# A change to a kernel

A Trainium2 kernel in Tile. Each change is traced through the code before it is run; then its result is given, and at the end why.

## The inputs

The reference program's inputs, by name, type and shape:

~~~text
x: float32 [64, 128, 512]
cond_1024: float32 [64, 512]
L0_cond_Wz: float32 [1024, 512]
L0_cond_bz: float32 [512]
L0_cond_Wr: float32 [1024, 512]
L0_cond_br: float32 [512]
L0_cond_Wh: float32 [1024, 512]
L0_cond_bh: float32 [512]
L0_cond_Wp: float32 [512, 512]
L0_cond_bp: float32 [512]
~~~

## The kernel

This version passes the check below.

~~~python
from contextlib import ExitStack
import concourse.bass as bass
import concourse.tile as tile
from concourse import mybir
from concourse.bass import ts
from concourse.masks import make_identity
from concourse._compat import with_exitstack
F32 = mybir.dt.float32
BF16 = mybir.dt.bfloat16
U16 = mybir.dt.uint16
AF = mybir.ActivationFunctionType
PSUM = bass.MemoryType.PSUM
@with_exitstack
def kernel_body(
    ctx: ExitStack,
    tc: tile.TileContext,
    x: bass.AP,
    h0: bass.AP,
    Wz: bass.AP,
    bz: bass.AP,
    Wr: bass.AP,
    br: bass.AP,
    Wh: bass.AP,
    bh: bass.AP,
    Wp: bass.AP,
    bp: bass.AP,
    out: bass.AP,
):
    nc = tc.nc
    B, T, D = x.shape
    H = h0.shape[1]
    P = 128
    S = 2
    N = H // S
    C = N // P
    K = D // P
    Q4 = 4
    CHUNK = 4
    FIRST = 2
    R, Z, H_ = range(3)
    assert B * S == P and D == H and T % 8 == 0
    const = ctx.enter_context(tc.tile_pool(name="const", bufs=1))
    xrp = ctx.enter_context(tc.tile_pool(name="xr", bufs=2))
    one = ctx.enter_context(tc.tile_pool(name="one", bufs=1))
    xtp = ctx.enter_context(tc.tile_pool(name="xt", bufs=2))
    mbp = ctx.enter_context(tc.tile_pool(name="mb", bufs=3))
    two = ctx.enter_context(tc.tile_pool(name="two", bufs=2))
    ps_c = ctx.enter_context(tc.tile_pool(name="ps_c", bufs=1, space=PSUM))
    ps_tr = ctx.enter_context(tc.tile_pool(name="ps_tr", bufs=2, space=PSUM))
    ctx.enter_context(tc.manual_schedule())
    ident = const.tile([P, P], F32, name="ident")
    make_identity(nc, ident)
    ones = const.tile([1, B], F32, name="ones")
    nc.gpsimd.memset(ones, 1.0)
    ident16 = const.tile([P, P], BF16, name="ident16")
    nc.vector.tensor_copy(ident16, ident)
    wx = const.tile([P, K, 3, H], F32, name="wx")
    wh = [const.tile([P, K, H], F32, name=f"wh_{i}") for i in range(3)]
    wp = const.tile([P, K, H], F32, name="wp")
    tw = {n: const.tile([P, S, S, 3, P], F32, name=f"tw_{n}") for n in (2, 3, 4)}
    tt = const.tile([P, 7, 3, S, 3, P // 2], F32, name="tt")
    gates_in = (Wr, Wz, Wh)
    bias_row = tt.rearrange("p a b c d e -> p (a b c d e)")[0:1, : 4 * H].rearrange(
        "p (i n) -> p i n", i=4
    )
    def load_x(tile_, t0, n, j=0):
        for s in range(S):
            nc.sync.dma_start(
                out=tile_[s * B : (s + 1) * B, j : j + n, :], in_=x[:, t0 : t0 + n, ts(s, N)]
            )
    def load_w(wt, w, k0, k1, eng):
        eng.dma_start(
            out=wt[:, k0:k1, :],
            in_=w[k0 * P : k1 * P, :].rearrange("(k p) n -> p k n", p=P),
        )
    xr = {}
    def new_xr(g):
        xr[g] = xrp.tile([P, Q4, N], F32, tag="xr", name=f"xr_{g}")
    for i, b in enumerate((br, bh, bz, bp)):
        nc.scalar.dma_start(out=bias_row[:, i, :], in_=b.rearrange("(o n) -> o n", o=1))
    h_init = two.tile([P, N], F32, tag="h", name="h_init")
    new_xr(0)
    load_x(xr[0], 0, 2)
    for i in range(3):
        for k in (0, 2):
            load_w(wx[:, :, i, :], gates_in[i], k, k + 2, nc.sync if k == 0 else nc.scalar)
        if i == 0:
            for s in range(S):
                nc.scalar.dma_start(out=h_init[s * B : (s + 1) * B, :], in_=h0[:, ts(s, N)])
    for i in range(3):
        for k in (0, 2):
            load_w(wh[i], gates_in[i][D:, :], k, k + 2, nc.sync)
        if i == 0:
            load_x(xr[0], 2, 2, 2)
    dummy = const.tile([1, 1], F32, name="dummy")
    nc.scalar.activation(dummy, ones[:, 0:1], AF.Sigmoid)
    new_xr(1)
    load_x(xr[1], 4, 4)
    early = {}
    for g in (2, 3):
        early[g] = mbp.tile([P, 2, 2, 3, P], F32, tag="mb", name=f"early_{g}").rearrange(
            "p a b c d -> p (a b c d)"
        )[:, : Q4 * N].rearrange("p (t n) -> p t n", t=Q4)
    load_x(early[2], 8, 4)
    load_w(wp, Wp, 0, 4, nc.sync)
    load_x(early[3], 12, 4)
    rc = ps_c.tile([P, 2, N], F32, name="rc")
    zp = ps_c.tile([P, 2, N], F32, name="zp")
    slots = (rc[:, 0, :], zp[:, 0, :], rc[:, 1, :])
    slot_p = zp[:, 1, :]
    scratch = [ps_c.tile([P, 2 * N], F32, name=f"scratch_{n}") for n in "qrax"]
    q_ps, r_ps, a_ps, x_ps = (
        s[:, : 6 * P // 2].rearrange("p (m g u) -> p m g u", m=2, g=3) for s in scratch
    )
    bias = const.tile([P, C, 4, P], F32, name="bias")
    def cut(ps):
        return ps.rearrange("p (c n) -> p c n", c=C)
    for a, ps in enumerate((rc, zp)):
        for s in range(S):
            nc.tensor.matmul(
                ps[s * B : (s + 1) * B, :, :],
                lhsT=ones,
                rhs=bias_row[:, 2 * a : 2 * a + 2, ts(s, N)],
                start=True,
                stop=True,
            )
    for i, ps in ((R, slots[R]), (H_, slots[H_]), (Z, slots[Z]), (3, slot_p)):
        nc.vector.tensor_copy(bias[:, :, i, :], cut(ps))
    bias0 = bias[:, 0, 0:3, :]
    bias_d = const.tile([P, 3, P], F32, name="bias_d")
    nc.gpsimd.tensor_sub(bias_d, bias[:, 1, 0:3, :], bias0)
    def products(ps, lhs, rhs, start=False):
        for s in range(S):
            nc.tensor.matmul(
                ps[s * B : (s + 1) * B],
                lhsT=lhs,
                rhs=rhs(s),
                start=start,
                stop=True,
                skip_group_check=True,
            )
    def product(ps, lT, w, k, start=False):
        s0, c0 = divmod(k, C)
        products(ps, lT[:, c0, ts(s0, B)], lambda s: w[:, k, ts(s, N)], start)
    ORDER = [s * C + c for c in range(C) for s in range(S)]
    def copy(eng, dst, src):
        (eng.copy if eng is nc.scalar else eng.tensor_copy)(dst, src)
    def turn(src, dst, c, name, eng):
        pt = ps_tr.tile([P, 2, P], BF16, tag="tr", name=f"{name}_ps{c}")
        for s in range(S):
            words = src[:, c * P + s * B : c * P + (s + 1) * B].bitcast(BF16)
            for w in range(2):
                nc.tensor.transpose(
                    pt[s * B : (s + 1) * B, w, :],
                    words.rearrange("p (n w) -> p w n", w=2)[:, w, :],
                    ident16,
                )
        copy(
            eng,
            dst[:, c, :].bitcast(U16).rearrange("p (n w) -> p n w", w=2),
            pt.bitcast(U16).rearrange("p w n -> p n w"),
        )
    def new_T(tag, name):
        return two.tile([P, C, P], F32, tag=tag, name=name)
    xT = {}
    xs = {}
    xw = {}
    xv = {}
    def new_xT(g):
        if g not in xT:
            xT[g] = xtp.tile([P, Q4, C, P], F32, tag="xT", name=f"xT_{g}")
    def turn_x(t, eng=nc.vector):
        g, i = divmod(t, Q4)
        new_xT(g)
        src = xr[g] if g < 2 else early[g]
        for c in range(C):
            turn(src[:, i, :], xT[g][:, i], c, f"xT_{t}", eng)
    def load_xs(g):
        if g * Q4 < T:
            xs[g] = one.tile([P, Q4, N], F32, tag="xs", name=f"xs_{g}")
            load_x(xs[g], g * Q4, Q4)
    def words_x(g, i):
        if g * Q4 >= T:
            return
        if g not in xw:
            xw[g] = one.tile([P, Q4, 2, N], U16, tag="xw", name=f"xw_{g}")
        nc.gpsimd.tensor_copy(
            xw[g][:, i], xs[g][:, i, :].bitcast(U16).rearrange("p (n w) -> p w n", w=2)
        )
    def planes_x(g):
        if g * Q4 >= T:
            return
        xv[g] = one.tile([P, Q4, 2, C, P], U16, tag="xv", name=f"xv_{g}")
        nc.sync.dma_start_transpose(
            out=xv[g].rearrange("p t w c n -> p (t w c) n"),
            in_=xw[g].rearrange("p t w n -> p (t w n)"),
        )
    def join_x(g, i):
        if g * Q4 >= T:
            return
        new_xT(g)
        nc.scalar.copy(
            xT[g][:, i].bitcast(U16).rearrange("p c (n w) -> p w c n", w=2), xv[g][:, i]
        )
    def outer(kb, nb, ka):
        return wx[:, ka * C + kb, :, :].rearrange("p g (s n u) -> p n s g u", s=S, n=C)[:, nb]
    OPERAND = {
        1: lambda ka: outer(0, 0, ka),
        2: lambda ka: outer(1, 0, ka),
        3: lambda ka: outer(1, 1, ka),
        4: lambda ka: tw[4][:, ka],
        5: lambda ka: outer(0, 1, ka),
        6: lambda ka: tw[2][:, ka],
        7: lambda ka: tw[3][:, ka],
    }
    def inner(i, ka, na):
        return OPERAND[i](ka)[:, :, :, ts(na, P // 2)]
    def factor(i, j):
        return {
            1: lambda: inner(i, 0, 0),
            2: lambda: inner(i, 1, 0),
            3: lambda: inner(i, 1, 1),
            4: lambda: tt[:, i - 1, 2],
            5: lambda: inner(i, 0, 1),
            6: lambda: tt[:, i - 1, 0],
            7: lambda: tt[:, i - 1, 1],
        }[j]()
    def sum_outer():
        for ka in range(S):
            nc.vector.tensor_sub(tw[3][:, ka], outer(1, 1, ka), outer(0, 1, ka))
            nc.vector.tensor_add(tw[2][:, ka], tw[3][:, ka], outer(0, 0, ka))
            nc.vector.tensor_sub(tw[4][:, ka], outer(1, 0, ka), tw[2][:, ka])
    def sum_outer_1():
        for ka in range(S):
            nc.vector.tensor_sub(outer(0, 1, ka), outer(0, 1, ka), outer(0, 0, ka))
    def sum_inner(i, eng):
        eng.tensor_sub(tt[:, i - 1, 1], inner(i, 1, 1), inner(i, 0, 1))
        eng.tensor_add(tt[:, i - 1, 0], tt[:, i - 1, 1], inner(i, 0, 0))
        eng.tensor_sub(tt[:, i - 1, 2], inner(i, 1, 0), tt[:, i - 1, 0])
    def sum_inner_1(i, eng):
        eng.tensor_sub(inner(i, 0, 1), inner(i, 0, 1), inner(i, 0, 0))
    sx = {}
    def four(dst, top, low):
        half = B
        left, right = (lambda v: v[..., :half]), (lambda v: v[..., half:])
        nc.gpsimd.tensor_add(dst[0], left(low), right(low))
        nc.gpsimd.tensor_sub(dst[1], dst[0], left(top))
        nc.gpsimd.tensor_sub(dst[2], left(top), left(low))
        nc.gpsimd.tensor_sub(dst[3], right(top), dst[1])
    def sum_raw12(g):
        v = xT[g]
        sx[g, 12] = one.tile([P, 4, C, B], F32, tag="s12r", name=f"s12r_{g}")
        four([sx[g, 12][:, n] for n in range(4)], v[:, 0], v[:, 1])
    def sum_raw4(g):
        v = xT[g]
        sx[g, 4] = one.tile([P, 4, B], F32, tag="s4r", name=f"s4r_{g}")
        four([sx[g, 4][:, n] for n in range(4)], v[:, 2, 1], v[:, 3, 1])
    def sum_s12(g):
        v = xT[g]
        o = sx[g, "o12"] = one.tile([P, 2, 2, P], F32, tag="o12", name=f"o12_{g}")
        nc.gpsimd.tensor_add(o[:, 0], v[:, 2:4, 0, :], v[:, 2:4, 1, :])
        nc.gpsimd.tensor_sub(o[:, 1], o[:, 0], v[:, 0:2, 0, :])
        s = sx[g, 56] = one.tile([P, 4, 2, B], F32, tag="s56", name=f"s56_{g}")
        four([s[:, n] for n in range(4)], o[:, :, 0], o[:, :, 1])
    def sum_s34(g):
        v = xT[g]
        o = sx[g, "o34"] = one.tile([P, 2, 2, P], F32, tag="o34", name=f"o34_{g}")
        nc.gpsimd.tensor_sub(o[:, 0], v[:, 0:2, 0, :], v[:, 2:4, 0, :])
        nc.gpsimd.tensor_sub(o[:, 1], v[:, 0:2, 1, :], sx[g, "o12"][:, 1])
        s = sx[g, 73] = one.tile([P, 4, 2, B], F32, tag="s73", name=f"s73_{g}")
        four([s[:, n] for n in range(4)], o[:, :, 0], o[:, :, 1])
    def lhs(g, i, j):
        if i in (1, 2):
            rows, s = (xT[g][:, 0, i - 1], xT[g][:, 1, i - 1]), lambda n: sx[g, 12][:, n, i - 1]
        elif i == 4:
            rows, s = (xT[g][:, 2, 1], xT[g][:, 3, 1]), lambda n: sx[g, 4][:, n]
        else:
            key, tab, n0 = {
                5: ("o12", 56, 0), 6: ("o12", 56, 1), 7: ("o34", 73, 0), 3: ("o34", 73, 1)
            }[i]
            o = sx[g, key][:, n0]
            rows, s = (o[:, 0], o[:, 1]), lambda n: sx[g, tab][:, n, n0]
        if j in (1, 2):
            return rows[0][:, ts(j - 1, B)]
        if j == 4:
            return rows[1][:, ts(1, B)]
        return s({5: 0, 6: 1, 7: 2, 3: 3}[j])
    cp = {}
    G = {}
    def new_cp(q):
        if q not in cp:
            cp[q] = one.tile([P, C, 2, 3, P], F32, tag=f"cp{q % 2}", name=f"cp_{q}")
            for b in range(2):
                G[2 * q + b] = cp[q][:, :, b]
    def seed(i, t):
        if t < T:
            nc.scalar.copy(cut(slots[i]), G[t][:, :, i, :])
    queue = []
    pending = []
    def fill(n):
        for _ in range(min(n, len(queue))):
            unit, end = queue.pop(0)
            unit()
            if end is not None:
                pending.append(end)
    def read_out():
        while pending:
            pending.pop(0)()
    def plain(t):
        first, second = scratch[:2] if t % 2 == 0 else scratch[2:]
        regions = (first[:, :N], first[:, N:], second[:, :N])
        g, i = divmod(t, Q4)
        def end():
            new_cp(t // 2)
            nc.vector.tensor_add(
                G[t][:, :, 0:2, :],
                first.rearrange("p (g c n) -> p c g n", g=2, c=C),
                bias[:, :, 0:2, :],
            )
            nc.vector.tensor_add(G[t][:, :, 2, :], cut(second[:, :N]), bias[:, :, 2, :])
        units = [
            lambda e=e, k=k: product(
                regions[e], xT[g][:, i], wx[:, :, e, :], k, k == ORDER[0] and e != Z
            )
            for e in range(3)
            for k in ORDER
        ]
        return [(u, None) for u in units[:-1]] + [(units[-1], end)]
    MB = {}
    def batch(n, ms):
        def region(ps, m):
            return ps[:, m].rearrange("p g u -> p (g u)")
        def unit(ps, m, j, start):
            g, i = ms[m]
            products(
                region(ps, m), lhs(g, i, j), lambda s: factor(i, j)[:, s], start and m == 0
            )
        def units(ps, j, start):
            return [lambda m=m: unit(ps, m, j, start) for m in range(2)]
        def blocks():
            return MB[n].rearrange("p m b g (a u) -> p m b a g u", a=2)
        def end_1():
            MB[n] = mbp.tile([P, 2, 2, 3, P], F32, tag="mb", name=f"mb_{ms[0][0]}_{ms[0][1]}")
            for m, (g, i) in enumerate(ms):
                M[g, i] = MB[n][:, m]
            T2[n] = one.tile([P, 2, 3, P // 2], F32, tag="cx", name=f"cx_{ms[0][0]}_{ms[0][1]}")
            q1 = one.tile([P, 2, 3, P // 2], F32, tag="cq", name=f"cq_{ms[0][0]}_{ms[0][1]}")
            nc.scalar.copy(T2[n], x_ps)
            nc.scalar.copy(q1, q_ps)
            nc.vector.tensor_add(T2[n], r_ps, T2[n])
            nc.vector.tensor_add(blocks()[:, :, 0, 0], a_ps, q1)
        def end_2():
            q2 = one.tile([P, 2, 3, P // 2], F32, tag="cq", name=f"cq2_{ms[0][0]}_{ms[0][1]}")
            nc.scalar.copy(q2, q_ps)
            nc.vector.tensor_add(blocks()[:, :, 0, 1], r_ps, q2)
            nc.vector.tensor_add(blocks()[:, :, 1, 0], x_ps, q2)
            nc.vector.tensor_add(blocks()[:, :, 1, 1], T2[n], q2)
        free = units(a_ps, 2, True)
        one_ = units(q_ps, 1, True) + units(r_ps, 5, True) + units(x_ps, 7, True)
        two_ = units(x_ps, 4, False) + units(q_ps, 6, False) + units(r_ps, 3, False)
        seq = [(u, None) for u in free + one_ + two_]
        seq[7] = (seq[7][0], end_1)
        seq[13] = (seq[13][0], end_2)
        return seq
    M = {}
    T2 = {}
    def batches(g):
        if g * Q4 >= T:
            return []
        ms = [(g, i) for i in (1, 2, 6, 5, 7, 3, 4)] + [(g + 1, i) for i in (1, 6, 2, 5, 3, 7, 4)]
        return sum((batch((g, n), ms[2 * n : 2 * n + 2]) for n in range(7)), [])
    def flat(v):
        return v.rearrange("p b g u -> p (b g u)")
    def add(dst, a, b):
        nc.gpsimd.tensor_add(dst, a, b)
    def with_bias(g, i, v):
        m = M[g, i].rearrange("p b g u -> p b (g u)")
        nc.gpsimd.tensor_add(
            m, m, v.rearrange("p g u -> p (g u)").unsqueeze(1).to_broadcast([P, 2, 3 * P])
        )
    def c_block(g, a, nb):
        new_cp(2 * g + a)
        return flat(cp[2 * g + a][:, nb])
    def m_(g, i):
        return flat(M[g, i])
    def outer_1(g):
        with_bias(g, 1, bias0)
    def outer_c11(g):
        add(c_block(g, 0, 0), m_(g, 1), m_(g, 2))
    def outer_u1(g):
        add(m_(g, 6), m_(g, 6), m_(g, 1))
    def outer_5(g):
        with_bias(g, 5, bias_d)
        add(c_block(g, 0, 1), m_(g, 6), m_(g, 5))
    def outer_c12(g):
        add(c_block(g, 0, 1), c_block(g, 0, 1), m_(g, 3))
    def outer_u2(g):
        add(m_(g, 7), m_(g, 7), m_(g, 6))
    def outer_c22(g):
        add(c_block(g, 1, 1), m_(g, 7), m_(g, 5))
    def outer_c21(g):
        add(c_block(g, 1, 0), m_(g, 7), m_(g, 4))
    PLACES = (
        (6, 8, 6), (2, 6), (6, 6), (2, 6), (6, 8, 6), (2, 6), (2, 6), (6, 8),
    )
    turn_x(0)
    turn_x(1)
    h = h_init
    hT = new_T("hT", "hT_init")
    first = [
        [lambda e=e, k=k: product(slots[e], xT[0][:, 0], wx[:, :, e, :], k) for k in ORDER]
        for e in range(3)
    ]
    second = plain(1)
    for e in range(3):
        queue.extend(second[4 * e : 4 * e + 4])
        for n in range(4):
            first[e][n]()
            fill(1)
        if e == 0:
            for c in range(C):
                turn(h, hT, c, "hT_init", nc.vector)
    read_out()
    sum_outer()
    for i in (1, 2, 3, 6, 7, 4):
        sum_inner(i, nc.gpsimd)
        if i > 3:
            sum_inner_1(i, nc.gpsimd)
    for t in range(T):
        g, j = divmod(t, Q4)
        prop = j == CHUNK - 1 and t < T - 1
        last = t == T - 1
        pair, u = divmod(t - 3, 8)
        even, odd = FIRST + 2 * pair, FIRST + 2 * pair + 1
        here = pair >= 0 and even * Q4 < T
        places = PLACES[u]
        if t < 3:
            queue.extend(plain(2 * t + 2) + plain(2 * t + 3))
            places = (12, 12)
        elif t == 3:
            queue.extend(batches(FIRST))
            places = (8, 8, 6)
        elif u == 7:
            queue.extend(batches(even + 2))
        for k in ORDER:
            product(slots[R], hT, wh[R], k)
        if t == 0:
            turn_x(2)
            turn_x(3)
        elif t == 1:
            turn_x(6)
            turn_x(7)
        elif t == 2:
            turn_x(10)
            turn_x(11)
        elif t in (3, 4):
            turn_x(2 * t + 6)
            turn_x(2 * t + 7)
        read_out()
        if u == 0 and pair >= 1:
            outer_u2(odd - 2)
        if t == 3:
            for i in (1, 2, 3):
                sum_inner_1(i, nc.vector)
        r = two.tile([P, N], F32, tag="r", name=f"r_{t}")
        rh = two.tile([P, N], F32, tag="rh", name=f"rh_{t}")
        for c in range(C):
            nc.scalar.activation(r[:, ts(c, P)], slots[R][:, ts(c, P)], AF.Sigmoid)
            nc.vector.tensor_mul(rh[:, ts(c, P)], r[:, ts(c, P)], h[:, ts(c, P)])
        seed(R, t + 1)
        for k in ORDER[: 2 if last else K]:
            product(slots[Z], hT, wh[Z], k)
        rhT = new_T("rhT", f"rhT_{t}")
        for c in range(C):
            turn(rh, rhT, c, f"rhT_{t}", nc.vector)
        if last:
            for k in ORDER[2:]:
                product(slots[Z], hT, wh[Z], k)
        z = two.tile([P, N], F32, tag="z", name=f"z_{t}")
        keep = two.tile([P, N], F32, tag="keep", name=f"keep_{t}")
        nc.scalar.activation(z, slots[Z], AF.Sigmoid)
        nc.scalar.activation(keep, slots[Z], AF.Sigmoid, scale=-1.0)
        nc.vector.tensor_mul(keep, keep, h)
        seed(Z, t + 1)
        if prop:
            nc.scalar.copy(cut(slot_p), bias[:, :, 3, :])
        if last:
            nc.gpsimd.tensor_add(xr[g][:, j, :], xr[g][:, j, :], keep)
        fill(places[0])
        for k in ORDER:
            product(slots[H_], rhT, wh[H_], k)
        read_out()
        if pair >= 0:
            for n in range(2):
                if u in (5, 6):
                    join_x(even + 2, 2 * (u - 5) + n)
                elif u in (1, 3) and pair >= 1:
                    join_x(odd, u - 1 + n)
        cand = two.tile([P, N], F32, tag="cand", name=f"cand_{t}")
        h_new = two.tile([P, N], F32, tag="h", name=f"h_{t}")
        for c in range(C):
            nc.scalar.activation(cand[:, ts(c, P)], slots[H_][:, ts(c, P)], AF.Tanh)
            nc.vector.tensor_mul(cand[:, ts(c, P)], cand[:, ts(c, P)], z[:, ts(c, P)])
            if last:
                o = xr[g][:, j, ts(c, P)]
                nc.vector.tensor_add(o, o, cand[:, ts(c, P)])
                continue
            nc.vector.tensor_add(h_new[:, ts(c, P)], cand[:, ts(c, P)], keep[:, ts(c, P)])
        seed(H_, t + 1)
        fill(places[1] - 3 if places[1] > 6 else 4)
        h = h_new
        if not last:
            hT = new_T("hT", f"hT_{t}")
            turn(h, hT, 0, f"hT_{t}", nc.vector)
            fill(1)
            turn(h, hT, 1, f"hT_{t}", nc.scalar)
        fill(2 if places[1] > 6 else 1)
        if t == 2:
            sum_outer_1()
        if t == 3:
            sum_inner(5, nc.vector)
            sum_inner_1(5, nc.vector)
        if prop:
            for k in ORDER:
                product(slot_p, hT, wp, k)
            read_out()
            h = two.tile([P, N], F32, tag="hprop", name=f"hprop_{t}")
            for c in range(C):
                nc.scalar.activation(h[:, ts(c, P)], slot_p[:, ts(c, P)], AF.Tanh)
            fill(places[2] - 2)
            hT = new_T("hT", f"hpT_{t}")
            for c in range(C):
                turn(h, hT, c, f"hpT_{t}", (nc.vector, nc.scalar)[c])
            fill(2)
        if t == 0:
            turn_x(4)
            turn_x(5)
        elif t == 1:
            turn_x(8)
            turn_x(9)
        if not last:
            nc.gpsimd.tensor_add(xr[g][:, j, :], xr[g][:, j, :], h_new)
        if pair >= 0:
            if u == 0 and pair >= 1:
                outer_c22(odd - 2)
                outer_c21(odd - 2)
            if here:
                if u == 0:
                    sum_s34(even)
                    outer_1(even)
                elif u == 1:
                    outer_c11(even)
                    sum_raw12(odd)
                elif u == 2:
                    outer_u1(even)
                    outer_5(even)
                    sum_raw4(even)
                elif u == 3:
                    outer_c12(even)
                    outer_u2(even)
                    outer_c22(even)
                    sum_s12(odd)
                elif u == 4:
                    outer_c21(even)
                    outer_1(odd)
                    sum_s34(odd)
                elif u == 5:
                    outer_u1(odd)
                    outer_c11(odd)
                    sum_raw4(odd)
                elif u == 7:
                    outer_5(odd)
                    outer_c12(odd)
        if u == 7 and pair >= -1 and (even + 2) * Q4 < T:
            sum_raw12(even + 2)
            sum_s12(even + 2)
        if pair >= 0:
            if u in (1, 2):
                for n in range(2):
                    words_x(even + 2, 2 * (u - 1) + n)
            if u in (5, 6):
                for n in range(2):
                    words_x(odd + 2, 2 * (u - 5) + n)
        n = 0
        if t >= T - CHUNK:
            n = {T - 2: 3, T - 1: 1}.get(t, 0)
        elif j == Q4 - 1:
            n = 4
        if n:
            for s in range(S):
                eng = nc.scalar if last and s else nc.sync
                eng.dma_start(
                    out=out[:, t - n + 1 : t + 1, ts(s, N)],
                    in_=xr[g][s * B : (s + 1) * B, j - n + 1 : j + 1, :],
                )
        if j == 1 and g >= 1 and (g + 1) * Q4 < T:
            new_xr(g + 1)
            load_x(xr[g + 1], (g + 1) * Q4, Q4)
        if t == 0:
            load_xs(4)
        if pair >= 0:
            if u == 3:
                planes_x(even + 2)
                load_xs(odd + 2)
            elif u == 6:
                planes_x(odd + 2)
                load_xs(even + 4)
_INS = [
    "x",
    "cond_1024",
    "L0_cond_Wz",
    "L0_cond_bz",
    "L0_cond_Wr",
    "L0_cond_br",
    "L0_cond_Wh",
    "L0_cond_bh",
    "L0_cond_Wp",
    "L0_cond_bp",
]
_OUTS = [((64, 128, 512), "float32")]
def kernel(**inputs):
    import numpy as _np
    import concourse.bacc as _bacc
    import concourse.tile as _tile
    from concourse import mybir as _mybir
    from concourse.bass_utils import run_bass_kernel_spmd as _run
    nc = _bacc.Bacc("TRN2", target_bir_lowering=False, num_devices=1)
    arrays, args = {}, []
    for name in _INS:
        a = _np.ascontiguousarray(inputs[name])
        arrays[f"in_{name}_dram"] = a
        args.append(nc.dram_tensor(f"in_{name}_dram", a.shape, _mybir.dt.from_np(a.dtype), kind="ExternalInput").ap())
    for i, (shape, dtype) in enumerate(_OUTS):
        dt = _mybir.dt.from_np(_np.dtype(dtype))
        args.append(nc.dram_tensor(f"out_{i}_dram", shape, dt, kind="ExternalOutput").ap())
    with _tile.TileContext(nc) as tc:
        kernel_body(tc, *args)
    r = _run(nc, [arrays], core_ids=[0])
    got = tuple(r.results[0][f"out_{i}_dram"] for i in range(len(_OUTS)))
    return got[0]
~~~

## The check

Each version is built for the chip and then run in the instruction-level simulator with its race detector on. The run must end, and the outputs must be finite and agree with the reference within bounds. A version can fail by a data race, a semaphore race, a deadlock, NaN or inf, wrong values, a read of memory that it has not written, or a refusal by the build. The simulator fills memory that was never written with NaN and refuses most reads of bytes that still belong to an earlier tile. Tile gives a tile its slot at its first write; tiles of one tag take their slots in the order in which the code first writes them, while other ready work may be reordered; a deadlock over slots is found when the kernel is built.

## Change 1, to the kernel above

~~~diff
--- before.py
+++ after.py
@@ -354,7 +354,7 @@
             nc.scalar.copy(q2, q_ps)
             nc.vector.tensor_add(blocks()[:, :, 0, 1], r_ps, q2)
             nc.vector.tensor_add(blocks()[:, :, 1, 0], x_ps, q2)
-            nc.vector.tensor_add(blocks()[:, :, 1, 1], T2[n], q2)
+            nc.vector.tensor_add(blocks()[:, :, 1, 1], q_ps, T2[n])
         free = units(a_ps, 2, True)
         one_ = units(q_ps, 1, True) + units(r_ps, 5, True) + units(x_ps, 7, True)
         two_ = units(x_ps, 4, False) + units(q_ps, 6, False) + units(r_ps, 3, False)
@@ -462,12 +462,11 @@
         if t == 3:
             for i in (1, 2, 3):
                 sum_inner_1(i, nc.vector)
-        r = two.tile([P, N], F32, tag="r", name=f"r_{t}")
         rh = two.tile([P, N], F32, tag="rh", name=f"rh_{t}")
         for c in range(C):
-            nc.scalar.activation(r[:, ts(c, P)], slots[R][:, ts(c, P)], AF.Sigmoid)
-            nc.vector.tensor_mul(rh[:, ts(c, P)], r[:, ts(c, P)], h[:, ts(c, P)])
-        seed(R, t + 1)
+            pr = slots[R][:, ts(c, P)]
+            nc.scalar.activation(pr, pr, AF.Sigmoid)
+            nc.vector.tensor_mul(rh[:, ts(c, P)], pr, h[:, ts(c, P)])
         for k in ORDER[: 2 if last else K]:
             product(slots[Z], hT, wh[Z], k)
         rhT = new_T("rhT", f"rhT_{t}")
@@ -479,8 +478,9 @@
         z = two.tile([P, N], F32, tag="z", name=f"z_{t}")
         keep = two.tile([P, N], F32, tag="keep", name=f"keep_{t}")
         nc.scalar.activation(z, slots[Z], AF.Sigmoid)
-        nc.scalar.activation(keep, slots[Z], AF.Sigmoid, scale=-1.0)
-        nc.vector.tensor_mul(keep, keep, h)
+        nc.scalar.activation(slots[Z], slots[Z], AF.Sigmoid, scale=-1.0)
+        nc.vector.tensor_mul(keep, slots[Z], h)
+        seed(R, t + 1)
         seed(Z, t + 1)
         if prop:
             nc.scalar.copy(cut(slot_p), bias[:, :, 3, :])
@@ -496,16 +496,16 @@
                     join_x(even + 2, 2 * (u - 5) + n)
                 elif u in (1, 3) and pair >= 1:
                     join_x(odd, u - 1 + n)
-        cand = two.tile([P, N], F32, tag="cand", name=f"cand_{t}")
         h_new = two.tile([P, N], F32, tag="h", name=f"h_{t}")
         for c in range(C):
-            nc.scalar.activation(cand[:, ts(c, P)], slots[H_][:, ts(c, P)], AF.Tanh)
-            nc.vector.tensor_mul(cand[:, ts(c, P)], cand[:, ts(c, P)], z[:, ts(c, P)])
+            pc = slots[H_][:, ts(c, P)]
+            nc.scalar.activation(pc, pc, AF.Tanh)
+            nc.vector.tensor_mul(pc, pc, z[:, ts(c, P)])
             if last:
                 o = xr[g][:, j, ts(c, P)]
-                nc.vector.tensor_add(o, o, cand[:, ts(c, P)])
+                nc.vector.tensor_add(o, pc, o)
                 continue
-            nc.vector.tensor_add(h_new[:, ts(c, P)], cand[:, ts(c, P)], keep[:, ts(c, P)])
+            nc.vector.tensor_add(h_new[:, ts(c, P)], pc, keep[:, ts(c, P)])
         seed(H_, t + 1)
         fill(places[1] - 3 if places[1] > 6 else 4)
         h = h_new
@@ -538,8 +538,6 @@
         elif t == 1:
             turn_x(8)
             turn_x(9)
-        if not last:
-            nc.gpsimd.tensor_add(xr[g][:, j, :], xr[g][:, j, :], h_new)
         if pair >= 0:
             if u == 0 and pair >= 1:
                 outer_c22(odd - 2)
@@ -581,6 +579,8 @@
             if u in (5, 6):
                 for n in range(2):
                     words_x(odd + 2, 2 * (u - 5) + n)
+        if not last:
+            nc.gpsimd.tensor_add(xr[g][:, j, :], xr[g][:, j, :], h_new)
         n = 0
         if t >= T - CHUNK:
             n = {T - 2: 3, T - 1: 1}.get(t, 0)
~~~

### Trace

1. The diff by hunk, in order.
 - `end_2`: the last add reads `q_ps` (PSUM) and `T2[n]` in place of `T2[n]` and `q2`.
 - R gate: the `r` tile goes. Sigmoid runs in place on `slots[R]`, and VectorE reads it from PSUM. `seed(R, t + 1)` is taken out here.
 - Z gate: the second sigmoid writes `slots[Z]` in place, `keep` is the product of that and `h`, and `seed(R, t + 1)` now stands before `seed(Z, t + 1)`.
 - Candidate: the `cand` tile goes. Tanh and the product with `z` run in place on `slots[H_]`; the final adds read `pc`.
 - The GPSIMD residual add into `xr` moves from before the `outer_*` work to after `words_x`.

2. Shapes. H = D = 512, S = 2, N = 256, C = 2, K = 4, P = 128. `rc` is [128, 2, 256] fp32, which is 2048 bytes, one bank: R in columns 0-255, H_ in 256-511. `zp` is a second bank: Z, then `slot_p`. Four scratch banks and two `tr` banks make eight, unchanged. SBUF only shrinks (`r` and `cand` go).

3. `end_2`. Is the value the same? `q2` was `nc.scalar.copy(q2, q_ps)`, an fp32 copy, and no matmul of the queue stands between that copy and the add, as both are inside one `end`. So q_ps + T2 equals T2 + q2. The operands are one PSUM and one SBUF tensor; the Trainium skill's PSUM page allows VectorE at most one tensor input from PSUM, and that holds. ScalarE reads the bank too, but the VectorE adds before this one consume `q2`, so the copy has finished. The next PE write into that bank is a later unit of `queue`, traced after this read, hence a WAR edge. Closed.

4. R gate, t = 0. `slots[R]` holds bias plus x products plus h products. c = 0: ScalarE rewrites columns 0-127, then VectorE multiplies them by `h`. c = 1: ScalarE rewrites columns 128-255 of the same bank. Can ScalarE's c = 1 write meet VectorE's c = 0 read? The bytes are disjoint, but the bank and quadrants are shared, and the PSUM page says such a pair collides. Both are accesses to the one tile `rc`, and Tile serializes any same-bank pair of two engines within a tensor. The c = 1 activation therefore waits for the c = 0 multiply: slower, ordered.

5. The delayed `seed(R, t + 1)`. Who touches `slots[R]` between the old and new places? `product(slots[Z], ...)` writes `zp`; `turn(rh, ...)` writes `ps_tr`. Nothing reads or writes the R columns after the two multiplies, and the seed's write waits for these as WAR. Does `G[t + 1]` survive the delay? It changes in `end` through `read_out()` and in the GPSIMD `outer_*` calls; none lies between. The tag `cp0`/`cp1` had a later reader anyway, `seed(H_, t + 1)`. The next R products come at t + 1, after the seed. At t = 127 the seed is skipped and no R product follows. Middle trip t = 63 has the same order.

6. Accumulation bits. Do in-place ScalarE and VectorE writes disturb them? The PSUM page states that only TensorE changes the bits. The bias matmuls with `start=True` set them over all 512 columns of both banks on both 64-partition halves, and every later product into the slots has start False. So a seed written by ScalarE is added to, whatever sigmoid or tanh stood there earlier. The stale sigmoid in R is fully replaced, as the seed covers all 256 columns.

7. Z gate. `z` is taken from the raw `slots[Z]` first, on ScalarE; only then is the slot overwritten with sigmoid(-x). Both are ScalarE instructions over the same bytes, tracked by Tile. `keep` is first written by `tensor_mul(keep, slots[Z], h)`, so it is not read before a write. `seed(Z)` waits for that read. At a prop step (t = 3) the copy into `slot_p`, same bank, follows the seed on ScalarE. At t = 127 all four Z products, including `ORDER[2:]`, are traced before `z`. Holds.

8. Can PE's H_ products into `rc` meet the R accesses? `seed(R)` is traced before them and waits for VectorE; the products wait for the seed by the bank rule. H_ columns still carry the seed of the previous trip, which R's in-place writes do not reach.

9. Candidate. For c = 0: ScalarE tanh in place, `tensor_mul(pc, pc, z)` with one PSUM and one SBUF input and an fp32 PSUM output, then `h_new` from `pc` and `keep`. The write to PSUM is 4-byte, as the rule asks. In and out are the identical pattern, so no partial overlap arises, and a PSUM operand rules out the 2-port mode. VectorE's read of `pc` after its own write is a same-engine RAW; the DRAIN does not make that safe, but Tile tracks RAW and emits the wait. Then tanh c = 1 waits on the bank. At t = 127 `o` becomes `pc + o`, with `o` already holding x + keep. `seed(H_)` follows the last VectorE read.

10. The residual add. Does anything between old and new place read `xr[g][:, j]` expecting the sum? The `outer_*`, `sum_*` and `words_x` calls use `M`, `cp`, `xT`, `xs`, `xw`. The output DMA comes after: t = 7 stores j = 0..3, the add of j = 3 just before. `turn_x(4)` and `turn_x(5)` at t = 0 read xr[1] before its adds at t = 4, 5. `load_x(xr[g + 1])` also stays after.

11. Slots. `h` has two slots, so h_{t+2} waits for the add of h_t, now behind more GPSIMD work. Could that work wait on h_{t+2}? At u = 5, `words_x(odd + 2, ...)` waits for the `xw` slot, freed by `planes_x(even + 2)` at u = 3, and for `xs`, loaded there too. `sum_*` tags wait for products traced earlier. All point backwards, so no cycle.

12. The riskiest new access is VectorE's multiply in bank `rc` beside ScalarE's activation of the other column half; Tile's same-bank serialization within the tile `rc` closes it. Values are the same fp32 quantities, and no fault was found. The forecast is that the version passes.

Verdict before the run: it passes the check (chance of passing: 88 in 100).

### Result

The version deadlocked.

~~~text
DeadlockException: Deadlock detected!
Tile cp_3_714 (needed by I-715, InstTensorTensor from kernel.py::315) is waiting for a slot of tag 'cp1' of pool 'one' (bufs=1); all of that tag's slots are held by cp_1_365.
If the tiles on a line above must be live at the same time, raise bufs= for their tag or give some of them another tag.
  line 636, in kernel: with _tile.TileContext(nc) as tc:
~~~

## Trying a fix

`cp_3` needs the one `cp1` slot, which `cp_1` holds. I-715, an InstTensorTensor, is the first VectorE add of `plain(6)`'s `end`, run at t = 2 by the `read_out()` after the H_ products. `cp_1` holds G[2] and G[3], whose last reader, `seed(H_, 3)`, is traced later in that trip. Formerly ScalarE needed only its two tanh reads before that seed. The in-place `nc.scalar.activation(pc, pc, AF.Tanh)` with `tensor_mul(pc, pc, ...)` makes the seed wait for VectorE reads, which stand behind the blocked add in VectorE's order. This closes the cycle. Deferring the `end` behind the seed keeps the PSUM candidate and needs no SBUF. `cp_2` replaces finished `cp_0`; from `cp_4` on, GPSIMD's first writes follow the last seeds.

~~~diff
--- before.py
+++ after.py
@@ -490,5 +490,6 @@
         for k in ORDER:
             product(slots[H_], rhT, wh[H_], k)
-        read_out()
+        if t != 2:
+            read_out()
         if pair >= 0:
             for n in range(2):
~~~

Both ends pending from t = 2 now run at the `read_out()` after the R products of t = 3, behind `seed(H_, 3)`. Until then `plain(7)` writes only `scratch[2:]`, while `plain(6)` waits in `scratch[:2]`; batch units start after both reads. G[6] is first seeded at t = 5. No slot or bank is added. The `mb` writes, recounted, follow their old readers. A later fault hidden by the build error remains possible, but none is apparent. Chance of passing: 88 in 100.

The patched version passed the check.

The pass confirms that deferring `plain(6)`'s `end` at t = 2 breaks the cycle, and that no other fault stood behind it in the check. It is no proof for a chip, where the patched version was not run. The patch cures the fault and keeps the PSUM candidate. It gives up the chance to read out `plain(6)` beside the t = 2 candidate: both ends now run at t = 3. The message also names raising `bufs=`, which was not tried.

## Why change 1 failed

The rule: by the check's text a tile takes its slot at its first write, and by the message that write waits while earlier tiles hold all of the tag's slots. A slot is free only when the last use of its holder is done. Where `tc.manual_schedule()` fixes each engine's order, as here, a first write may therefore be traced ahead of that use only if the use needs nothing that stands behind the write on the waiting engine. Before the change that held: tanh wrote to `cand`, so VectorE's multiplies read SBUF and `seed(H_, t + 1)` needed nothing that stood behind that add on VectorE.

On a chip. The build stops while the instructions are being ordered, so no program exists and nothing reaches a chip.

The trace in hindsight. Step 9 ended with "`seed(H_)` follows the last VectorE read." That is the new edge, but it was taken as harmless ordering; what already stood ahead on VectorE was not asked. Step 5 even named `seed(H_, t + 1)` as a later reader of `cp0`/`cp1`, but looked for writers only between the old and the new place of `seed(R, t + 1)`. Step 11 followed the `h`, `xw`, `xs` and `sum_*` slots, did not visit `cp`, and generalised falsely: "All point backwards, so no cycle."

The printed code shows the place: `tag=f"cp{q % 2}"` in a pool of `bufs=1`, and 12 units of `plain(6)` against `places = (12, 12)`, which puts its `end` before the candidate loop. At t = 0 the same `read_out()` first writes cp_1 with no holder, and at t = 1 it writes cp_2, whose cp_0 readers are all traced at t = 0. That is why the patched version needs its guard at t = 2 alone.

To carry over. When an elementwise chain moves in place into PSUM, the instruction that refills that region gains a wait on the engine that now reads it. Check whether an earlier instruction of that engine waits for a slot that is freed only once that refill is done.
